# A change to a kernel

A Trainium2 kernel in Tile for eight cores. Each change is traced through the code before it is run; then its result is given, and at the end why.

## The inputs

From the reference program:

~~~python
kernel_name = 'mk_adaln_d1_jaxref_r8_39fba8'
~~~

The reference program's inputs, by name, type and shape, before any split over the cores:

~~~text
L0_attn_x: bfloat16 [1, 2048, 128]
L0_attn_W_attn: bfloat16 [128, 384]
L0_attn_b_attn: bfloat16 [384]
L0_attn_W_proj: bfloat16 [128, 128]
L0_attn_b_proj: bfloat16 [128]
L0_ffn_router_w: bfloat16 [8, 128]
L0_ffn_w1: bfloat16 [8, 512, 128]
L0_ffn_w2: bfloat16 [8, 128, 512]
L0_ffn_expert_scale: bfloat16 [8]
L0_c: bfloat16 [1, 128]
L0_wmod: bfloat16 [128, 768]
~~~

## The kernel

This version passes the check below. Lines that stand in the diff are not repeated here, as marked.

~~~python
import numpy as np
import ml_dtypes
import concourse.bass as bass
import concourse.tile as tile
from concourse import mybir
BF = mybir.dt.bfloat16
F16 = mybir.dt.float16
F32 = mybir.dt.float32
I32 = mybir.dt.int32
U32 = mybir.dt.uint32
ALU = mybir.AluOpType
ACT = mybir.ActivationFunctionType
ENG = mybir.EngineType
T = 2048
NT = 256
NB = 16
H = 16
E = 8
FT = 4
EPS = 1e-5
BIG = 30000.0
def input_shard_spec():
    return {}
def _bf(a):
    return np.ascontiguousarray(a).astype(ml_dtypes.bfloat16)
def _tables():
    p = np.arange(128)
    s = np.arange(128)
    mask = np.zeros((8, 128, 128), np.float16)
    for i in range(8):
        for jl in range(16):
            mask[i, (p % 64) == jl, :] = np.where(s > 8 * jl + i, -BIG, 0.0)
    tq = np.ones((8, 3, NT), np.float16)
    for i in range(8):
        tq[i, 1, :] = -(8 * np.arange(NT) + i)
    cst = np.zeros((128, 128 + 64), np.float16)
    cst[:, 0:128] = np.eye(128)
    for jl in range(16):
        for m in range(4):
            cst[(p % 64) == jl, 128 + 16 * m + jl] = 1.0
    sk = np.ones((2, T), np.float16)
    sk[0] = np.arange(T)
    aux = np.zeros((2, 2, 2, 128), np.float32)
    for rp in range(2):
        for half in range(2):
            r = 2 * rp + half
            aux[0, 0, rp, 64 * half + 32] = 2.0 ** (-4 * r)
            aux[0, 1, rp, 64 * half + 33] = 2.0 ** (-4 * r)
            aux[1, 0, rp, 64 * half + 32] = 1.0
            aux[1, 1, rp, 64 * half + 33] = 1.0
    f32 = np.zeros((128, 12), np.float32)
    for m in range(4):
        q = p % 64
        f32[(q < 32) & (q // 8 == m), m] = 8 ** -0.5
        f32[(q == 32) | (q == 33), m] = 2.0 ** (-(m + 1))
    f32[:, 4:12] = np.arange(8)
    return mask, tq, cst, sk, _bf(aux), f32
def bank_tasks(a, b):
    segs = []
    for kb in range(NB):
        ja = max(a, 16 * kb)
# ... lines 62 to 82 stand in the diff
    x = ins["L0_attn_x"]
    out = outs[0]
    tmask, ttq, tcst, tsk, taux, tf32 = _tables()
    dMask = nc.inline_tensor(tmask, name="tabMask")
    dTq = nc.inline_tensor(ttq, name="tabTq")
    dCst = nc.inline_tensor(tcst, name="tabCst")
    dSk = nc.inline_tensor(tsk, name="tabSk")
    dAux = nc.inline_tensor(taux, name="tabAux")
    dF32 = nc.inline_tensor(tf32, name="tabF32")
    pid = nc.sync.partition_id()
    TILES = [(0, 128), (128, 192), (192, 256)]
    with (
        tc.sbuf_pool(name="w", bufs=1) as W,
        tc.sbuf_pool(name="pp", bufs=3) as PP,
# ... lines 97 to 103 stand in the diff
        def psm(shape, dt, name):
            return PM.tile(shape, dt, tag="m", name=name)
        xf = x[0]
# ... lines 107 to 127 stand in the diff
        nc.gpsimd.dma_start(out=auxl[34:35, 1].rearrange("o r (h c) -> o r h c", h=2)[:, :, :, 0:32],
# ... lines 129 to 150 stand in the diff
        nc.gpsimd.dma_start(out=rw[:], in_=ins["L0_ffn_router_w"][:, :])
        esb = W.tile([128, E], BF, name="esb")
        nc.gpsimd.dma_start(out=esb[:], in_=ins["L0_ffn_expert_scale"].rearrange("(o c) -> o c", o=1).broadcast_to([128, E]))
        w1T = W.tile([128, E, 512], BF, name="w1T")
        w2T = W.tile([128, FT, E, 128], BF, name="w2T")
# ... lines 156 to 267 stand in the diff
        xrB = W.tile([64, 2, 128], F32, name="xrB")
        w2g = W.tile([128, FT, E, 128], BF, name="w2g")
        rwT = W.tile([128, 8], F32, name="rwT")
        id32 = W.tile([128, 128], F32, name="id32")
        def prep_steps():
            scb = W.tile([128, 128], BF, name="scb")
            nc.vector.tensor_copy(scb[:], sc[:].to_broadcast([128, 128]))
            nc.gpsimd.tensor_copy(id32[:], id16)
            idb = W.tile([8, 8], BF, name="idb")
# ... lines 277 to 283 stand in the diff
            gs = W.tile([128, 2, 128], F32, name="gs")
            nc.vector.tensor_copy(gs[:], gp[:])
            g1 = W.tile([128, 2, 128], F32, name="g1")
            nc.gpsimd.tensor_scalar(g1[:], gs[:], 0.0, 2.0, ALU.is_ge, ALU.mult)
            nc.gpsimd.tensor_scalar(g1[:], g1[:], -1.0, None, ALU.add)
            g2 = W.tile([128, 2, 128], F32, name="g2")
            nc.gpsimd.tensor_tensor(g2[:], gs[:], g1[:], ALU.mult)
# ... lines 291 to 297 stand in the diff
            bpp = psm([128, 128], F32, "bpp")
            nc.tensor.matmul(bpp[:], bvb[:], Wp[:], start=True, stop=True)
            bt = W.tile([128, 128], F32, name="bt")
            nc.vector.tensor_tensor(bt[:], bpp[:], bpb[:], ALU.add)
            nc.gpsimd.tensor_tensor(bt[:], bt[:], gg[:, 0, :], ALU.mult)
            nc.gpsimd.tensor_tensor(xrA[:], xo[:, 0, :], bt[:], ALU.add)
# ... lines 304 to 310 stand in the diff
        mineB = W.tile([64, 2, 128], BF, name="mineB")
        def qk(hs):
            task, rp = hs["task"], hs["rp"]
            S = PS.tile([128, 2, 512], F32, tag="s", name="S")
            hs["S"] = S
            off = 0
            for si, (kb, ja, nn) in enumerate(task["segs"]):
                jd = ja - 16 * kb
                for half in range(2):
                    pr = slice(64 * half, 64 * half + 64)
                    nc.tensor.matmul(S[:, half, off:off + 4 * nn], KT[pr, rp, 128 * kb:128 * kb + 128], Qt[pr, rp, :, ja:ja + nn],
                                     start=(si == 0), stop=(jd >= 16), skip_group_check=True)
                if jd < 16:
                    w = 16 - jd
                    for half in range(2):
                        pr = slice(64 * half, 64 * half + 64)
                        nc.tensor.matmul(S[:, half, off:off + 4 * nn].rearrange("p (m j) -> p m j", m=4)[:, :, 0:w], mskt[pr, :], oneh[pr, :, jd:16],
                                         start=False, stop=True, skip_group_check=True)
                off += 4 * nn
            task["tot"] = off
        def ex(hs):
            task, rp = hs["task"], hs["rp"]
            if rp == 0:
                task["P"] = PP.tile([128, 4, 512], BF, tag="p", name="P")
            n = task["tot"]
            nc.scalar.activation(task["P"][:, 2 * rp:2 * rp + 2, 0:n], hs["S"][:, :, 0:n], ACT.Exp)
        def av(task):
            off = 0
            O, a = task["O"], task["a"]
            for (kb, ja, nn) in task["segs"]:
                for m in range(4):
                    for r in range(4):
                        nc.tensor.matmul(O[32 * r:32 * r + 9, m, ja - a:ja - a + nn], Vt[:, kb, 4 * r + m, :], task["P"][:, r, off + m * nn:off + m * nn + nn],
                                         start=(task["first"] and kb == task["segs"][0][0] and m == 0),
                                         stop=(task["last"] and kb == task["segs"][-1][0] and m == 3), skip_group_check=True)
                off += 4 * nn
# ... lines 347 to 435 stand in the diff
                for q in range(ge):
                    e = ge * g + q
                    if e == E - 1:
                        na = mine
# ... lines 440 to 537 stand in the diff
            ib = cc.remote_dma_broadcast_einops(everyB[:], mineB[:], remote_sem=rb, repeat="R p t f -> S p R t f")
            cc.wait_inc(ra, ia, acquire=[everyA[:]])
            cc.wait_inc(rb, ib, acquire=[everyB[:]])
        nc.sync.dma_start(out=out[0, 0:1024, :].rearrange("(p i) c -> p i c", i=8), in_=everyA[:])
        for u in range(2):
            (nc.scalar if u else nc.sync).dma_start(out=out[0, 1024 + 512 * u:1536 + 512 * u, :].rearrange("(p i) c -> p i c", i=8), in_=everyB[:, :, u, :])
~~~

## The check

Each version is built for the chip and then run in the instruction-level simulator with its race detector on. The run must end, and the outputs must be finite and agree with the reference within bounds. A version can fail by a data race, a semaphore race, a deadlock, NaN or inf, wrong values, a read of memory that it has not written, or a refusal by the build. The simulator fills memory that was never written with NaN and refuses most reads of bytes that still belong to an earlier tile. Tile gives a tile its slot at its first write; tiles of one tag take their slots in the order in which the code first writes them, while other ready work may be reordered; a deadlock over slots is found when the kernel is built.

## Change 1, to the kernel above

~~~diff
--- before.py
+++ after.py
@@ -62,21 +62,11 @@
         if ja < b:
             segs.append((kb, ja, b - ja))
     out = []
-    i, k = 0, len(segs) - 1
-    while i <= k:
-        cap = 128
-        cur = [segs[i]]
-        used = segs[i][2]
-        i += 1
-        while i <= k and used + segs[i][2] <= cap:
-            cur.append(segs[i])
-            used += segs[i][2]
-            i += 1
-        while k >= i and used + segs[k][2] <= cap:
-            cur.append(segs[k])
-            used += segs[k][2]
-            k -= 1
-        out.append(cur)
+    for sg in segs:
+        if out and sum(u[2] for u in out[-1]) + sg[2] <= 128:
+            out[-1].append(sg)
+        else:
+            out.append([sg])
     return out
 def kernel(tc, ins, outs):
     nc = tc.nc
@@ -97,7 +87,7 @@
         tc.sbuf_pool(name="wk", bufs=2) as WK,
         tc.psum_pool(name="ps", bufs=2) as PS,
         tc.psum_pool(name="po", bufs=1) as PO,
-        tc.psum_pool(name="pm", bufs=2) as PM,
+        tc.psum_pool(name="pm", bufs=3) as PM,
         nc.allow_non_contiguous_dma(reason="small"),
         nc.allow_low_precision(reason="fp16"),
     ):
@@ -107,21 +97,37 @@
         xn = W.tile([128, NB, 128], BF, name="xn")
         def load_x(eng, c):
             eng.dma_start(out=xn[:, 4 * c:4 * c + 4, :], in_=xf[512 * c:512 * c + 512, :].rearrange("(b p) c -> p b c", p=128))
+        eps0 = W.tile([128, 1], F32, name="eps0")
+        nc.vector.memset(eps0[:], 0.0)
+        eps1 = W.tile([128, 1], F32, name="eps1")
+        nc.scalar.activation(eps1[:], eps0[:], ACT.Exp)
         xo = W.tile([128, 2, 128], BF, name="xo")
         xview = xf.rearrange("(t p i) c -> i p t c", t=2, p=128, i=8)
+        load_x(nc.scalar, 0)
+        nc.sync.dma_start(out=xo[:], in_=xview[bass.ds(pid, 1)].rearrange("o p t c -> (o p) t c"))
         cT = W.tile([128, 1], BF, name="cT")
         nc.scalar.dma_start(out=cT[:], in_=ins["L0_c"].rearrange("o c -> c o"))
-        load_x(nc.sync, 0)
         wm = W.tile([128, 768], BF, name="wm")
         nc.scalar.dma_start(out=wm[:], in_=ins["L0_wmod"][:, :])
-        nc.sync.dma_start(out=xo[:], in_=xview[bass.ds(pid, 1)].rearrange("o p t c -> (o p) t c"))
         Wa = W.tile([128, 384], BF, name="Wa")
         nc.scalar.dma_start(out=Wa[:], in_=ins["L0_attn_W_attn"][:, :])
-        load_x(nc.sync, 1)
         cst = W.tile([128, 192], F16, name="cst")
         nc.gpsimd.dma_start(out=cst[:], in_=dCst[:, :])
         id16 = cst[:, 0:128]
         oneh = cst[:, 128:192].rearrange("p (m j) -> p m j", m=4)
+        tqt = W.tile([35, NT], F16, name="tqt")
+        nc.sync.dma_start(out=tqt[32:35, :], in_=dTq[bass.ds(pid, 1)].rearrange("o r j -> (o r) j"))
+        cf = W.tile([128, 12], F32, name="cf")
+        nc.scalar.dma_start(out=cf[:], in_=dF32[:, :])
+        hm = cf[:, 0:4]
+        io8 = cf[:, 4:12]
+        load_x(nc.sync, 1)
+        mskt = W.tile([128, 128], F16, name="mskt")
+        nc.sync.dma_start(out=mskt[:], in_=dMask[bass.ds(pid, 1)].rearrange("o p s -> (o p) s"))
+        load_x(nc.sync, 2)
+        load_x(nc.sync, 3)
+        xo2 = W.tile([64, 2, 128], BF, name="xo2")
+        nc.sync.dma_start(out=xo2[:], in_=xf.rearrange("(t u p i) c -> i t p u c", t=2, u=2, p=64, i=8)[bass.ds(pid, 1), 1].rearrange("o p u c -> (o p) u c"))
         auxl = W.tile([35, 2, 2, 128], BF, name="auxl")
         nc.gpsimd.memset(auxl[:], 0.0)
         nc.gpsimd.dma_start(out=auxl[32:34], in_=dAux[:, :, :, :].rearrange("q k r m -> k q r m"))
@@ -129,22 +135,16 @@
                             in_=ins["L0_attn_b_attn"][0:128].rearrange("(o r h c) -> o r h c", o=1, r=2, h=2))
         skt = W.tile([34, T], F16, name="skt")
         nc.gpsimd.dma_start(out=skt[32:34, :], in_=dSk[:, :])
-        tqt = W.tile([35, NT], F16, name="tqt")
-        nc.sync.dma_start(out=tqt[32:35, :], in_=dTq[bass.ds(pid, 1)].rearrange("o r j -> (o r) j"))
-        mskt = W.tile([128, 128], F16, name="mskt")
-        nc.sync.dma_start(out=mskt[:], in_=dMask[bass.ds(pid, 1)].rearrange("o p s -> (o p) s"))
-        cf = W.tile([128, 12], F32, name="cf")
-        nc.scalar.dma_start(out=cf[:], in_=dF32[:, :])
-        hm = cf[:, 0:4]
-        io8 = cf[:, 4:12]
-        load_x(nc.sync, 2)
-        load_x(nc.sync, 3)
-        xo2 = W.tile([64, 2, 128], BF, name="xo2")
-        nc.sync.dma_start(out=xo2[:], in_=xf.rearrange("(t u p i) c -> i t p u c", t=2, u=2, p=64, i=8)[bass.ds(pid, 1), 1].rearrange("o p u c -> (o p) u c"))
+        Wqk = W.tile([128, 2, 2, 2, 64], BF, name="Wqk")
+        nc.gpsimd.memset(Wqk[:], 0.0)
+        for q in range(2):
+            nc.gpsimd.tensor_copy(Wqk[:, q, :, :, 0:32], Wa[:, 128 * q:128 * q + 128].rearrange("p (r h c) -> p r h c", r=2, h=2))
         Wp = W.tile([128, 128], BF, name="Wp")
         nc.gpsimd.dma_start(out=Wp[:], in_=ins["L0_attn_W_proj"][:, :])
         bvc = W.tile([128, 1], BF, name="bvc")
         nc.gpsimd.dma_start(out=bvc[:], in_=ins["L0_attn_b_attn"][256:384].rearrange("(c o) -> c o", o=1))
+        Vt = W.tile([128, NB, H, 9], F16, name="Vt")
+        nc.gpsimd.memset(Vt[:, :, :, 8:9], 1.0)
         bpb = W.tile([128, 128], BF, name="bpb")
         nc.gpsimd.dma_start(out=bpb[:], in_=ins["L0_attn_b_proj"].rearrange("(o c) -> o c", o=1).broadcast_to([128, 128]))
         rw = W.tile([8, 128], BF, name="rw")
@@ -156,112 +156,188 @@
         nc.sync.dma_start_transpose(out=w1T[:].rearrange("p e f -> p (e f)"), in_=ins["L0_ffn_w1"].rearrange("e f d -> (e f) d"))
         nc.sync.dma_start_transpose(out=w2T[:].rearrange("p t e d -> p t (e d)"), in_=ins["L0_ffn_w2"].rearrange("e d f -> (e d) f"))
         OA = PO.tile([128, 4, 128], F32, name="OA")
-        OB = PO.tile([128, 4, 128], F32, name="OB")
         nc.vector.memset(OA[:], 0.0)
-        nc.vector.memset(OB[:], 0.0)
-        epst = W.tile([128, 1], F32, name="epst")
-        nc.vector.memset(epst[:], EPS)
-        Vt = W.tile([128, NB, H, 9], F16, name="Vt")
-        nc.gpsimd.memset(Vt[:, :, :, 8:9], 1.0)
-        Wqk = W.tile([128, 2, 2, 2, 64], BF, name="Wqk")
-        nc.gpsimd.memset(Wqk[:], 0.0)
-        for q in range(2):
-            nc.gpsimd.tensor_copy(Wqk[:, q, :, :, 0:32], Wa[:, 128 * q:128 * q + 128].rearrange("p (r h c) -> p r h c", r=2, h=2))
-        ec = W.tile([128, 1], F32, name="ec")
-        nc.scalar.activation(ec[:], cT[:], ACT.Exp, scale=-1.0)
-        ec1 = W.tile([128, 1], F32, name="ec1")
-        nc.vector.tensor_scalar(ec1[:], ec[:], 1.0, None, ALU.add)
-        rc = W.tile([128, 1], F32, name="rc")
-        nc.vector.reciprocal(rc[:], ec1[:])
-        sc = W.tile([128, 1], BF, name="sc")
-        nc.vector.tensor_tensor(sc[:], rc[:], cT[:], ALU.mult)
-        mp = psm([128, 8], F32, "mp")
-        for k in (0, 1, 3, 4):
-            nc.tensor.matmul(mp[:, k:k + 1], wm[:, 128 * k:128 * k + 128], sc[:], start=True, stop=True)
-        mod = W.tile([128, 6], F32, name="mod")
-        nc.vector.tensor_copy(mod[:, 0:2], mp[:, 0:2])
-        nc.vector.tensor_copy(mod[:, 3:5], mp[:, 3:5])
-        ca1 = W.tile([128, 2], F32, name="ca1")
-        nc.vector.tensor_scalar(ca1[:, 0:1], mod[:, 1:2], 1.0, None, ALU.add)
-        nc.vector.tensor_scalar(ca1[:, 1:2], mod[:, 4:5], 1.0, None, ALU.add)
         NS = NB + 2
+        IDX_O = (0, 5)
+        def kidx(kb):
+            return 1 + kb if kb < 4 else 2 + kb
         bn = W.tile([128, NS, 6], F32, name="bn")
-        dd = W.tile([128, NS], F32, name="dd")
-        mm = W.tile([128, NS], F32, name="mm")
-        d2 = W.tile([128, NS], F32, name="d2")
-        vv = W.tile([128, NS], F32, name="vv")
-        mean = W.tile([128, NS], F32, name="mean")
-        lnv = W.tile([128, NS], F32, name="lnv")
-        rs = W.tile([128, NS], F32, name="rs")
+        sv = {k: W.tile([128, NS], F32, name="sv" + k) for k in ("dd", "mm", "d2", "vv", "mean", "a0", "b0", "c0", "a1", "b1", "rs")}
+        ii = W.tile([128, NS], I32, name="svi")
+        yi = W.tile([128, NS], I32, name="svy")
         xh = W.tile([128, NS, 128], F16, name="xh")
         def src(b):
-            return xo[:, b, :] if b < 2 else xn[:, b - 2, :]
-        def stats(lo, hi):
-            for b in range(lo, hi):
-                nc.vector.bn_stats(bn[:, b, :], src(b))
-            g = slice(lo, hi)
-            nc.vector.tensor_tensor(dd[:, g], bn[:, g, 1], bn[:, g, 4], ALU.subtract)
-            nc.vector.tensor_tensor(mm[:, g], bn[:, g, 2], bn[:, g, 5], ALU.add)
-            nc.vector.tensor_tensor(d2[:, g], dd[:, g], dd[:, g], ALU.mult)
-            nc.vector.scalar_tensor_tensor(mean[:, g], dd[:, g], 0.5, bn[:, g, 4], ALU.mult, ALU.add)
-            nc.vector.scalar_tensor_tensor(vv[:, g], d2[:, g], 32.0, mm[:, g], ALU.mult, ALU.add)
-            nc.scalar.activation(lnv[:, g], vv[:, g], ACT.Ln, scale=1.0 / 128, bias=epst[:])
-            nc.scalar.activation(rs[:, g], lnv[:, g], ACT.Exp, scale=-0.5)
+            if b in IDX_O:
+                return xo[:, IDX_O.index(b), :]
+            return xn[:, b - 1 if b < 5 else b - 2, :]
+        def bstat(b):
+            nc.vector.bn_stats(bn[:, b, :], src(b))
+        def stats_ops(g):
+            V = nc.vector
+            t = {k: v[:, g] for k, v in sv.items()}
+            V.tensor_tensor(t["dd"], bn[:, g, 1], bn[:, g, 4], ALU.subtract)
+            V.scalar_tensor_tensor(t["mm"], bn[:, g, 2], 128 * EPS, bn[:, g, 5], ALU.add, ALU.add)
+            yield
+            V.tensor_tensor(t["d2"], t["dd"], t["dd"], ALU.mult)
+            V.scalar_tensor_tensor(t["mean"], t["dd"], 0.5, bn[:, g, 4], ALU.mult, ALU.add)
+            yield
+            V.scalar_tensor_tensor(t["vv"], t["d2"], 32.0, t["mm"], ALU.mult, ALU.add)
+            yield
+            V.tensor_scalar(ii[:, g], t["vv"].bitcast(I32), 1, None, ALU.logical_shift_right)
+            yield
+            V.tensor_scalar(yi[:, g], ii[:, g], -1.0, float(0x5F3759DF), ALU.mult, ALU.add)
+            yield
+            y0 = yi[:, g].bitcast(F32)
+            V.tensor_tensor(t["a0"], y0, y0, ALU.mult)
+            yield
+            V.scalar_tensor_tensor(t["b0"], t["a0"], -0.5, t["vv"], ALU.mult, ALU.mult)
+            yield
+            V.scalar_tensor_tensor(t["c0"], t["b0"], 1.5, y0, ALU.add, ALU.mult)
+            yield
+            V.tensor_tensor(t["a1"], t["c0"], t["c0"], ALU.mult)
+            yield
+            q = float(np.sqrt(128.0))
+            V.scalar_tensor_tensor(t["b1"], t["a1"], -0.5 * q, t["vv"], ALU.mult, ALU.mult)
+            yield
+            V.scalar_tensor_tensor(t["rs"], t["b1"], 1.5 * q, t["c0"], ALU.add, ALU.mult)
+            yield
         def norm(eng, b):
-            eng.tensor_scalar(xh[:, b, :], src(b), mean[:, b:b + 1], rs[:, b:b + 1], ALU.subtract, ALU.mult)
+            eng.tensor_scalar(xh[:, b, :], src(b), sv["mean"][:, b:b + 1], sv["rs"][:, b:b + 1], ALU.subtract, ALU.mult)
         hT = W.tile([128, T], F16, name="hT")
         hTo = W.tile([128, NT], F16, name="hTo")
         KT = W.tile([128, 2, T], F16, name="KT")
         Qt = W.tile([128, 2, 4, NT], F16, name="Qt")
-        def kv_steps(c, acts):
+        ec1 = W.tile([128, 1], F32, name="ec1")
+        rc = W.tile([128, 1], F32, name="rc")
+        sc = W.tile([128, 1], BF, name="sc")
+        ec = W.tile([128, 1], F32, name="ec")
+        mod = W.tile([128, 6], F32, name="mod")
+        ca1 = W.tile([128, 2], F32, name="ca1")
+        def kaux(kp, rp, s):
+            nc.tensor.matmul(kp, auxl[32:34, 0, rp, :], skt[32:34, s], start=True, stop=False, skip_group_check=True)
+        def kmain(kp, rp, s):
+            nc.tensor.matmul(kp, Wqk[:, 1, rp].rearrange("p h c -> p (h c)"), hT[:, s], start=False, stop=True, skip_group_check=True)
+        def vproj(b0, nb, eng):
+            vp = psm([128, nb, 128], F32, f"vp{b0}")
+            for u in range(nb):
+                b = b0 + u
+                nc.tensor.matmul(vp[:, u, :], hT[:, 128 * b:128 * b + 128], Wa[:, 256:384], start=True, stop=True)
+            ov = Vt[:, b0:b0 + nb, :, 0:8].rearrange("p b h d -> p (b h) d")
+            iv = vp[:].rearrange("p b (h d) -> p (b h) d", d=8)
+            if eng is nc.scalar:
+                nc.scalar.copy(ov, iv)
+            else:
+                eng.tensor_copy(ov, iv)
+        def qaux(qp, rp, t):
+            nc.tensor.matmul(qp, auxl[32:35, 1, rp, :], tqt[32:35, 128 * t:128 * t + 128], start=True, stop=False)
+        def qmain(qp, rp, t):
+            nc.tensor.matmul(qp, Wqk[:, 0, rp].rearrange("p h c -> p (h c)"), hTo[:, 128 * t:128 * t + 128], start=False, stop=True)
+        def qevac(qp, rp, t):
+            nc.vector.tensor_tensor(Qt[:, rp, :, 128 * t:128 * t + 128], qp.unsqueeze(1).to_broadcast([128, 4, 128]), hm.unsqueeze(2).to_broadcast([128, 4, 128]), ALU.mult)
+        with tc.manual_schedule(engines={ENG.PE, ENG.Activation, ENG.DVE}):
+            nc.scalar.activation(ec[:], cT[:], ACT.Exp, scale=-1.0)
+            for b in (1, 2, 3, 4):
+                bstat(b)
+            nc.vector.tensor_scalar(ec1[:], ec[:], 1.0, None, ALU.add)
+            bstat(0)
+            nc.vector.reciprocal(rc[:], ec1[:])
+            so = stats_ops(slice(0, 5))
+            next(so)
+            nc.vector.tensor_tensor(sc[:], rc[:], cT[:], ALU.mult)
+            next(so)
+            qp = PS.tile([128, 2, 2, 128], F32, tag="s", name="qp")
+            kp0 = PS.tile([128, 2, 512], F32, tag="s", name="kp0")
+            mp = psm([128, 8], F32, "mp")
+            for k in (0, 1, 3, 4):
+                nc.tensor.matmul(mp[:, k:k + 1], wm[:, 128 * k:128 * k + 128], sc[:], start=True, stop=True)
+            kaux(kp0[:, 0, :], 0, slice(0, 512))
+            kaux(kp0[:, 1, :], 1, slice(0, 512))
+            next(so)
+            next(so)
+            next(so)
+            nc.vector.tensor_copy(mod[:, 0:2], mp[:, 0:2])
+            next(so)
+            nc.vector.tensor_copy(mod[:, 3:5], mp[:, 3:5])
+            next(so)
+            nc.vector.tensor_scalar(ca1[:, 0:1], mod[:, 1:2], 1.0, None, ALU.add)
+            next(so)
+            nc.vector.tensor_scalar(ca1[:, 1:2], mod[:, 4:5], 1.0, None, ALU.add)
+            for _ in so:
+                pass
+            for b in (0, 1, 2, 3, 4):
+                norm(nc.vector, b)
+            otp = psm([128, NT], F16, "otp")
+            tp = psm([128, 512], F16, "tp0")
+            nc.tensor.transpose(otp[:, 0:128], xh[:, 0, :], id16)
+            nc.scalar.activation(hTo[:, 0:128], otp[:, 0:128], ACT.Identity, scale=ca1[:, 0:1], bias=mod[:, 0:1])
+            for u in range(4):
+                nc.tensor.transpose(tp[:, 128 * u:128 * u + 128], xh[:, 1 + u, :], id16)
+                if u == 1:
+                    for rp in range(2):
+                        qaux(qp[:, rp, 0, :], rp, 0)
+                        qmain(qp[:, rp, 0, :], rp, 0)
+                    nc.scalar.activation(hT[:, 0:256], tp[:, 0:256], ACT.Identity, scale=ca1[:, 0:1], bias=mod[:, 0:1])
+            qevac(qp[:, 0, 0, :], 0, 0)
+            nc.scalar.activation(hT[:, 256:512], tp[:, 256:512], ACT.Identity, scale=ca1[:, 0:1], bias=mod[:, 0:1])
+            kmain(kp0[:, 0, 0:256], 0, slice(0, 256))
+            kmain(kp0[:, 1, 0:256], 1, slice(0, 256))
+            nc.scalar.copy(KT[:, 0, 0:256], kp0[:, 0, 0:256])
+            qevac(qp[:, 1, 0, :], 1, 0)
+            nc.scalar.copy(KT[:, 1, 0:256], kp0[:, 1, 0:256])
+            kmain(kp0[:, 0, 256:512], 0, slice(256, 512))
+            kmain(kp0[:, 1, 256:512], 1, slice(256, 512))
+            nc.vector.tensor_copy(KT[:, :, 256:512], kp0[:, :, 256:512])
+            vproj(0, 4, nc.vector)
+        def kv_steps(c):
             tp = psm([128, 512], F16, f"tp{c}")
             for u in range(4):
-                nc.tensor.transpose(tp[:, 128 * u:128 * u + 128], xh[:, 2 + 4 * c + u, :], id16)
+                nc.tensor.transpose(tp[:, 128 * u:128 * u + 128], xh[:, kidx(4 * c + u), :], id16)
             s = slice(512 * c, 512 * c + 512)
             nc.vector.tensor_scalar(hT[:, s], tp[:], ca1[:, 0:1], mod[:, 0:1], ALU.mult, ALU.add)
-            yield
+            yield 2
             for rp in range(2):
                 kp = psm([128, 512], F32, f"kp{c}{rp}")
-                nc.tensor.matmul(kp[:], Wqk[:, 1, rp].rearrange("p h c -> p (h c)"), hT[:, s], start=True, stop=False)
-                nc.tensor.matmul(kp[:], auxl[32:34, 0, rp, :], skt[32:34, s], start=False, stop=True)
-                if acts and rp == 1:
-                    nc.scalar.copy(KT[:, rp, s], kp[:])
-                else:
-                    nc.vector.tensor_copy(KT[:, rp, s], kp[:])
-                yield
-            vp = psm([128, 4, 128], F32, f"vp{c}")
-            for u in range(4):
-                b = 4 * c + u
-                nc.tensor.matmul(vp[:, u, :], hT[:, 128 * b:128 * b + 128], Wa[:, 256:384], start=True, stop=True)
-            ov = Vt[:, 4 * c:4 * c + 4, :, 0:8].rearrange("p b h d -> p (b h) d")
-            iv = vp[:].rearrange("p b (h d) -> p (b h) d", d=8)
-            if acts:
-                nc.scalar.copy(ov, iv)
-            else:
-                nc.vector.tensor_copy(ov, iv)
-            yield
-        stats(0, 6)
-        for b in (1, 0, 2, 3, 4, 5):
-            norm(nc.vector, b)
-        otp = psm([128, NT], F16, "otp")
-        for t in (1, 0):
-            nc.tensor.transpose(otp[:, 128 * t:128 * t + 128], xh[:, t, :], id16)
-        nc.scalar.activation(hTo[:], otp[:], ACT.Identity, scale=ca1[:, 0:1], bias=mod[:, 0:1])
-        qp = PS.tile([128, 2, NT], F32, tag="s", name="qp")
-        for rp in range(2):
-            nc.tensor.matmul(qp[:, rp, :], Wqk[:, 0, rp].rearrange("p h c -> p (h c)"), hTo[:], start=True, stop=False)
-            nc.tensor.matmul(qp[:, rp, :], auxl[32:35, 1, rp, :], tqt[32:35, :], start=False, stop=True)
-        for _ in kv_steps(0, True):
-            pass
-        for t in (1, 0):
+                kaux(kp[:], rp, s)
+                kmain(kp[:], rp, s)
+                nc.vector.tensor_copy(KT[:, rp, s], kp[:])
+                yield 1
+            vproj(4 * c, 4, nc.vector)
+            yield 1
+        def early_steps():
+            for b in range(6, 10):
+                bstat(b)
+            for _ in stats_ops(slice(6, 10)):
+                pass
+            for b in range(6, 8):
+                norm(nc.vector, b)
+            for b in range(8, 10):
+                norm(nc.gpsimd, b)
+            bstat(5)
+            for b in range(10, NS):
+                bstat(b)
+            yield 3
+            yield from kv_steps(1)
+            for _ in stats_ops(slice(5, 6)):
+                pass
+            for _ in stats_ops(slice(10, NS)):
+                pass
+            norm(nc.vector, 5)
+            for b in range(10, NS):
+                norm(nc.gpsimd if b % 3 == 0 else nc.vector, b)
+            yield 3
+            otp = psm([128, 128], F16, "otp1")
+            nc.tensor.transpose(otp[:], xh[:, 5, :], id16)
+            nc.vector.tensor_scalar(hTo[:, 128:256], otp[:], ca1[:, 0:1], mod[:, 0:1], ALU.mult, ALU.add)
+            yield 1
+            qp = psm([128, 2, 128], F32, "qp1")
             for rp in range(2):
-                j = slice(128 * t, 128 * t + 128)
-                nc.vector.tensor_tensor(Qt[:, rp, :, j], qp[:, rp, j].unsqueeze(1).to_broadcast([128, 4, 128]), hm.unsqueeze(2).to_broadcast([128, 4, 128]), ALU.mult)
-        stats(6, NS)
-        dmy = W.tile([128, 1], F32, name="dmy")
-        nc.scalar.activation(dmy[:], rs[:, NS - 1:NS], ACT.Tanh)
-        for b in range(6, NS):
-            norm(nc.gpsimd, b)
+                qaux(qp[:, rp, :], rp, 1)
+                qmain(qp[:, rp, :], rp, 1)
+            for rp in range(2):
+                qevac(qp[:, rp, :], rp, 1)
+            yield 1
+            yield from kv_steps(2)
+            yield from kv_steps(3)
         gg = W.tile([128, 2, 128], F32, name="gg")
         Wpg = W.tile([128, 128], F16, name="Wpg")
         xrA = W.tile([128, 128], F32, name="xrA")
@@ -277,7 +353,7 @@
             nc.vector.tensor_copy(idb[:], cst[0:8, 0:8])
             bvb = W.tile([128, 128], F16, name="bvb")
             nc.vector.tensor_copy(bvb[:], bvc[:].to_broadcast([128, 128]))
-            yield
+            yield 1
             gp = psm([128, 2, 128], F32, "gp")
             nc.tensor.matmul(gp[:, 0, :], scb[:], wm[:, 256:384], start=True, stop=True)
             nc.tensor.matmul(gp[:, 1, :], scb[:], wm[:, 640:768], start=True, stop=True)
@@ -291,7 +367,7 @@
             nc.gpsimd.tensor_scalar(g2[:], g2[:], 0.25, None, ALU.max)
             nc.gpsimd.tensor_tensor(gg[:], g2[:], g1[:], ALU.mult)
             nc.gpsimd.tensor_tensor(Wpg[:], Wp[:], gg[:, 0, :], ALU.mult)
-            yield
+            yield 1
             rwp = psm([128, 8], BF, "rwp")
             nc.tensor.transpose(rwp[:], rw[:], idb[:])
             nc.vector.tensor_copy(rwT[:], rwp[:])
@@ -304,7 +380,7 @@
             nc.gpsimd.tensor_tensor(xrB[:], xo2[:], bt[0:64, :].unsqueeze(1).to_broadcast([64, 2, 128]), ALU.add)
             nc.gpsimd.tensor_tensor(w2g[:].rearrange("p t e d -> p (t e) d"), w2T[:].rearrange("p t e d -> p (t e) d"),
                                     gg[:, 1, :].unsqueeze(1).to_broadcast([128, FT * E, 128]), ALU.mult)
-            yield
+            yield 1
         everyA = W.tile([128, 8, 128], BF, name="everyA")
         everyB = W.tile([64, 8, 2, 128], BF, name="everyB")
         mineA = W.tile([128, 128], BF, name="mineA")
@@ -347,89 +423,97 @@
         def tasks_of(k):
             a, b = TILES[k]
             lst = bank_tasks(a, b)
-            O = (OA, OB, OA)[k]
+            O = OA
             return [dict(segs=s, O=O, a=a, tile=k, first=(i == 0), last=(i == len(lst) - 1)) for i, s in enumerate(lst)]
-        def post_steps(k, zp=None, final=False):
+        lock = []
+        def post_steps(k, final=False):
             a, b = TILES[k]
             n = b - a
-            O = (OA, OB, OA)[k]
             nm = f"t{k}"
+            V = nc.vector
             xr = xrA[:] if k == 0 else xrB[:, k - 1, :]
             mine = mineA[:] if k == 0 else mineB[:, k - 1, :]
             Os = W.tile([128, 4, n], F32, name=nm + "Os")
             if final:
-                nc.vector.tensor_copy(Os[:, 0:2, :], O[:, 0:2, 0:n])
-                nc.scalar.copy(Os[:, 2:4, :], O[:, 2:4, 0:n])
+                V.tensor_copy(Os[:, 0:2, :], OA[:, 0:2, 0:n])
+                nc.scalar.copy(Os[:, 2:4, :], OA[:, 2:4, 0:n])
             else:
-                nc.vector.tensor_copy(Os[:], O[:, :, 0:n])
-            yield
+                V.tensor_copy(Os[:], OA[:, :, 0:n])
+            yield 2
             OT = psm([n, 4, 4, 32], F32, nm + "OT")
             for m in range(4):
                 nc.tensor.transpose(OT[:, m, :, :].rearrange("p r c -> p (r c)"), Os[:, m, :], id32[:])
             rec = W.tile([n, 4, 4], F32, name=nm + "rec")
-            nc.vector.reciprocal(rec[:], OT[:, :, :, 8])
+            V.reciprocal(rec[:], OT[:, :, :, 8])
             Y = W.tile([n, 4, 4, 8], F16, name=nm + "Y")
-            nc.vector.tensor_tensor(Y[:].rearrange("p r m d -> p m r d"), OT[:, :, :, 0:8], rec[:].unsqueeze(3).to_broadcast([n, 4, 4, 8]), ALU.mult)
-            yield
+            V.tensor_tensor(Y[:].rearrange("p r m d -> p m r d"), OT[:, :, :, 0:8], rec[:].unsqueeze(3).to_broadcast([n, 4, 4, 8]), ALU.mult)
+            yield 2
             yp = psm([128, n], F16, nm + "yp")
             nc.tensor.transpose(yp[:], Y[:].rearrange("p r m d -> p (r m d)"), cst[0:n, 0:n])
             yT = W.tile([128, n], F16, name=nm + "yT")
-            nc.vector.tensor_copy(yT[:], yp[:])
-            yield
+            V.tensor_copy(yT[:], yp[:])
+            yield 1
             ap_ = psm([n, 128], F32, nm + "ap")
             nc.tensor.matmul(ap_[:], yT[:], Wpg[:], start=True, stop=True)
             x1 = W.tile([n, 128], F32, name=nm + "x1")
-            nc.vector.tensor_tensor(x1[:], ap_[:], xr, ALU.add)
+            V.tensor_tensor(x1[:], ap_[:], xr, ALU.add)
             b6 = W.tile([n, 6], F32, name=nm + "b6")
-            nc.vector.bn_stats(b6[:], x1[:])
+            V.bn_stats(b6[:], x1[:])
             mv = W.tile([n, 2], F32, name=nm + "mv")
-            nc.vector.bn_aggr(mv[:], b6[:])
+            V.bn_aggr(mv[:], b6[:])
             v2 = W.tile([n, 1], F32, name=nm + "v2")
-            nc.vector.tensor_scalar(v2[:], mv[:, 1:2], EPS, None, ALU.add)
-            yield
+            V.tensor_scalar(v2[:], mv[:, 1:2], EPS, None, ALU.add)
+            yield 1
             ii = W.tile([n, 1], I32, name=nm + "ni")
-            nc.vector.tensor_scalar(ii[:], v2[:].bitcast(I32), 1, None, ALU.logical_shift_right)
+            V.tensor_scalar(ii[:], v2[:].bitcast(I32), 1, None, ALU.logical_shift_right)
             yi = W.tile([n, 1], I32, name=nm + "ny")
-            nc.vector.tensor_scalar(yi[:], ii[:], -1.0, float(0x5F3759DF), ALU.mult, ALU.add)
+            V.tensor_scalar(yi[:], ii[:], -1.0, float(0x5F3759DF), ALU.mult, ALU.add)
             y_ = yi[:].bitcast(F32)
             for it in range(2):
                 t1 = W.tile([n, 1], F32, name=nm + f"na{it}")
-                nc.vector.tensor_tensor(t1[:], y_, y_, ALU.mult)
+                V.tensor_tensor(t1[:], y_, y_, ALU.mult)
                 t2 = W.tile([n, 1], F32, name=nm + f"nb{it}")
-                nc.vector.scalar_tensor_tensor(t2[:], t1[:], -0.5, v2[:], ALU.mult, ALU.mult)
+                V.scalar_tensor_tensor(t2[:], t1[:], -0.5, v2[:], ALU.mult, ALU.mult)
+                yield 1
                 y2 = W.tile([n, 1], F32, name=nm + f"nc{it}")
-                nc.vector.scalar_tensor_tensor(y2[:], t2[:], 1.5, y_, ALU.add, ALU.mult)
+                V.scalar_tensor_tensor(y2[:], t2[:], 1.5, y_, ALU.add, ALU.mult)
                 y_ = y2[:]
-                yield
             xq = W.tile([n, 128], F32, name=nm + "xq")
-            nc.vector.tensor_scalar(xq[:], x1[:], mv[:, 0:1], y_, ALU.subtract, ALU.mult)
-            yield
+            V.tensor_scalar(xq[:], x1[:], mv[:, 0:1], y_, ALU.subtract, ALU.mult)
+            yield 2
             hp = psm([128, n], F32, nm + "hp")
             nc.tensor.transpose(hp[:], xq[:], id32[0:n, 0:n])
             hB = W.tile([128, n], BF, name=nm + "hB")
-            nc.vector.tensor_scalar(hB[:], hp[:], ca1[:, 1:2], mod[:, 3:4], ALU.mult, ALU.add)
             hF = W.tile([128, n], F32, name=nm + "hF")
-            nc.vector.tensor_scalar(hF[:], hp[:], ca1[:, 1:2], mod[:, 3:4], ALU.mult, ALU.add)
-            yield
+            V.tensor_scalar(hB[:], hp[:], ca1[:, 1:2], mod[:, 3:4], ALU.mult, ALU.add)
+            if final:
+                nc.scalar.activation(hF[:], hp[:], ACT.Identity, scale=ca1[:, 1:2], bias=mod[:, 3:4])
+            else:
+                V.tensor_scalar(hF[:], hp[:], ca1[:, 1:2], mod[:, 3:4], ALU.mult, ALU.add)
+            yield 2
             ge = 512 // (4 * n)
             NG = E // ge
-            pool_z = zp if zp is not None else PM
-            ztag = "s" if zp is not None else "m"
+            st = {"acc": x1[:], "z": {}, "hh": {}}
             def zmm(g):
-                z = pool_z.tile([128, ge, FT, n], F32, tag=ztag, name=nm + "z")
+                z = PS.tile([128, 512], F32, tag="s", name=nm + "z") if final else psm([128, 512], F32, nm + "z")
+                st["z"][g] = z
+                zz = z[:].rearrange("p (g f t) -> p g f t", g=ge, f=FT)
                 for q in range(ge):
                     for f in range(FT):
-                        nc.tensor.matmul(z[:, q, f, :], w1T[:, ge * g + q, 128 * f:128 * f + 128], hB[:], start=True, stop=True)
-                return z
-            def act(z):
-                th = WK.tile([128, ge, FT, n], BF, tag="th", name=nm + "th")
+                        nc.tensor.matmul(zz[:, q, f, :], w1T[:, ge * g + q, 128 * f:128 * f + 128], hB[:], start=True, stop=True)
+            def act(g):
+                z = st["z"][g]
+                th = WK.tile([128, 512], BF, tag="th", name=nm + "th")
                 nc.scalar.activation(th[:], z[:], ACT.Tanh, scale=0.5)
                 hh = WK.tile([128, ge, FT, n], BF, tag="hh", name=nm + "hh")
-                nc.vector.scalar_tensor_tensor(hh[:].rearrange("p g f t -> p (g f t)"), th[:].rearrange("p g f t -> p (g f t)"), 1.0, z[:].rearrange("p g f t -> p (g f t)"), ALU.add, ALU.mult)
-                return hh
-            st = {"acc": x1[:]}
-            def ymm(g, hh):
-                y = psm([n, ge, 128], F32, nm + "y")
+                V.scalar_tensor_tensor(hh[:].rearrange("p g f t -> p (g f t)"), th[:], 1.0, z[:], ALU.add, ALU.mult)
+                st["hh"][g] = hh
+            def ymm(g):
+                hh = st["hh"][g]
+                if final:
+                    y = psm([n, ge, 128], F32, nm + "y")[:]
+                else:
+                    y = st["z"][g][0:n, 0:128 * ge].rearrange("p (g c) -> p g c", g=ge)
                 for q in range(ge):
                     for f in range(FT):
                         nc.tensor.matmul(y[:, q, :], hh[:, q, f, :], w2g[:, f, ge * g + q, :], start=(f == 0), stop=(f == FT - 1))
@@ -440,98 +524,105 @@
                     else:
                         na_t = W.tile([n, 128], F32, name=nm + f"acc{e}")
                         na = na_t[:]
-                    nc.vector.scalar_tensor_tensor(na, y[:, q, :], cb[:, e:e + 1], st["acc"], ALU.mult, ALU.add)
+                    V.scalar_tensor_tensor(na, y[:, q, :], cb[:, e:e + 1], st["acc"], ALU.mult, ALU.add)
                     st["acc"] = na
             lp = psm([n, 8], F32, nm + "lp")
+            if final:
+                zmm(0)
             nc.tensor.matmul(lp[:], hF[:], rwT[:], start=True, stop=True)
             if final:
-                zq = [zmm(0), zmm(1)]
+                zmm(1)
+                act(0)
             L = W.tile([n, 8], F32, name=nm + "L")
-            nc.vector.tensor_copy(L[:], lp[:])
+            V.tensor_copy(L[:], lp[:])
             m8 = W.tile([n, 8], F32, name=nm + "m8")
-            nc.vector.max(m8[:], L[:])
+            V.max(m8[:], L[:])
             nm1 = W.tile([n, 1], F32, name=nm + "nm1")
-            nc.vector.tensor_scalar(nm1[:], m8[:, 0:1], -1.0, None, ALU.mult)
+            V.tensor_scalar(nm1[:], m8[:, 0:1], -1.0, None, ALU.mult)
             ix = W.tile([n, 8], U32, name=nm + "ix")
-            nc.vector.max_index(ix[:], m8[:], L[:])
+            V.max_index(ix[:], m8[:], L[:])
             ixf = W.tile([n, 2], F32, name=nm + "ixf")
-            nc.vector.tensor_copy(ixf[:], ix[:, 0:2])
-            yield
+            V.tensor_copy(ixf[:], ix[:, 0:2])
+            yield 2
             ee = W.tile([n, 8], F32, name=nm + "ee")
             Z = W.tile([n, 1], F32, name=nm + "Z")
             nc.scalar.activation(ee[:], m8[:], ACT.Exp, bias=nm1[:], accum_out=Z[:])
             rz = W.tile([n, 1], F32, name=nm + "rz")
-            nc.vector.reciprocal(rz[:], Z[:])
+            V.reciprocal(rz[:], Z[:])
             de = W.tile([n, 1], F32, name=nm + "de")
-            nc.vector.tensor_scalar(de[:], ee[:, 1:2], 1.0, rz[:], ALU.subtract, ALU.mult)
-            if final:
-                hq = [act(zq[0])]
-            yield
+            V.tensor_scalar(de[:], ee[:, 1:2], 1.0, rz[:], ALU.subtract, ALU.mult)
+            yield 2
             eg = W.tile([n, 1], F32, name=nm + "eg")
             nc.scalar.activation(eg[:], de[:], ACT.Exp)
             if final:
-                hq.append(act(zq[1]))
+                act(1)
             eg1 = W.tile([n, 1], F32, name=nm + "eg1")
-            nc.vector.tensor_scalar(eg1[:], eg[:], 1.0, None, ALU.add)
+            V.tensor_scalar(eg1[:], eg[:], 1.0, None, ALU.add)
             tw = W.tile([n, 2], F32, name=nm + "tw")
-            nc.vector.reciprocal(tw[:, 0:1], eg1[:])
-            nc.vector.tensor_tensor(tw[:, 1:2], tw[:, 0:1], eg[:], ALU.mult)
+            V.reciprocal(tw[:, 0:1], eg1[:])
+            V.tensor_tensor(tw[:, 1:2], tw[:, 0:1], eg[:], ALU.mult)
             c1 = W.tile([n, 8], F32, name=nm + "c1")
-            nc.vector.tensor_scalar(c1[:], io8[0:n], ixf[:, 0:1], tw[:, 0:1], ALU.is_equal, ALU.mult)
+            V.tensor_scalar(c1[:], io8[0:n], ixf[:, 0:1], tw[:, 0:1], ALU.is_equal, ALU.mult)
             c2 = W.tile([n, 8], F32, name=nm + "c2")
-            nc.vector.tensor_scalar(c2[:], io8[0:n], ixf[:, 1:2], tw[:, 1:2], ALU.is_equal, ALU.mult)
+            V.tensor_scalar(c2[:], io8[0:n], ixf[:, 1:2], tw[:, 1:2], ALU.is_equal, ALU.mult)
             c3 = W.tile([n, 8], F32, name=nm + "c3")
-            nc.vector.tensor_tensor(c3[:], c1[:], c2[:], ALU.add)
+            V.tensor_tensor(c3[:], c1[:], c2[:], ALU.add)
             cb = W.tile([n, 8], F32, name=nm + "cb")
-            nc.vector.scalar_tensor_tensor(cb[:], c3[:], 0.5, esb[0:n], ALU.mult, ALU.mult)
+            V.scalar_tensor_tensor(cb[:], c3[:], 0.5, esb[0:n], ALU.mult, ALU.mult)
             if final:
                 for g in range(NG):
+                    ymm(g)
                     if g + 2 < NG:
-                        zq.append(zmm(g + 2))
-                    ymm(g, hq[g])
-                    if g + 2 < NG:
-                        hq.append(act(zq[g + 2]))
-            else:
-                z = zmm(0)
-                yield
-                for g in range(NG):
-                    hh = act(z)
-                    yield
-                    ymm(g, hh)
-                    if g + 1 < NG:
-                        z = zmm(g + 1)
-                    yield
-            yield
-        tA, tB, tC = tasks_of(0), tasks_of(1), tasks_of(2)
-        seq = tB[0:2] + tA + tB[2:] + tC
+                        zmm(g + 2)
+                        act(g + 2)
+                yield 1
+                return
+            while lock and lock[0] != k:
+                yield 1
+            lock.append(k)
+            slots = {}
+            for g in range(NG):
+                slots.setdefault(2 * g, []).append((zmm, g))
+                slots.setdefault(2 * g + 2, []).insert(0, (act, g))
+                slots.setdefault(2 * g + 3, []).insert(0, (ymm, g))
+            for t in range(max(slots) + 1):
+                for f, g in slots.get(t, []):
+                    f(g)
+                yield 1
+            lock.pop()
+        seq = tasks_of(0) + tasks_of(1) + tasks_of(2)
         halves = [dict(task=t, rp=rp) for t in seq for rp in range(2)]
-        bg = []
-        def bgstep():
-            while bg:
-                try:
-                    next(bg[0])
-                    return
-                except StopIteration:
-                    bg.pop(0)
-        bg.extend([kv_steps(1, False), prep_steps(), kv_steps(2, False), kv_steps(3, False)])
-        with tc.manual_schedule(engines={ENG.PE, ENG.Activation}):
+        streams = []
+        def start(gen, slot):
+            streams.append([gen, slot])
+        def bgstep(slot):
+            for st in list(streams):
+                if st[1] <= slot:
+                    try:
+                        st[1] = slot + next(st[0])
+                    except StopIteration:
+                        streams.remove(st)
+        start(early_steps(), 0)
+        start(prep_steps(), 1)
+        with tc.manual_schedule(engines={ENG.PE, ENG.Activation, ENG.DVE}):
             qk(halves[0])
             qk(halves[1])
+            pend = None
             for i, hs in enumerate(halves):
                 ex(hs)
                 if i + 2 < len(halves):
-                    need = max(s[0] for s in halves[i + 2]["task"]["segs"])
                     qk(halves[i + 2])
                 if hs["rp"] == 1:
                     t = hs["task"]
                     av(t)
                     if t["last"] and t["tile"] < 2:
-                        bg.append(post_steps(t["tile"]))
-                bgstep()
-            while bg:
-                bgstep()
-            for _ in post_steps(2, zp=PS, final=True):
-                pass
+                        start(post_steps(t["tile"]), i)
+                bgstep(i)
+            i = len(halves)
+            start(post_steps(2, final=True), i)
+            while streams:
+                bgstep(i)
+                i += 1
         with tc.collective(replica_groups=[list(range(8))], shared_outs=[everyA[:], everyB[:]], sems=2) as cc:
             ra, rb = cc.sems
             ia = cc.remote_dma_broadcast_einops(everyA[:], mineA[:], remote_sem=ra, repeat="R p f -> S p R f")
~~~

### Trace

1. The diff, hunk by hunk.
   - `bank_tasks`: packing becomes sequential greedy with the same cap of 128.
   - `PM` goes from 2 to 3 buffers.
   - Loads are reordered, and `eps0`/`eps1` are added.
   - `OB` goes, so `OA` serves all three tiles. `Wqk` and `Vt` move earlier.
   - Statistics use an integer seed plus Newton steps. `xh` is renumbered: 0 and 5 for `xo`, the rest through `kidx`.
   - A manual block covers PE, Activation and DVE for the first chunk and for query tile 0.
   - `kv_steps` and `early_steps` yield slot distances. `early_steps` writes `Qt` columns 128:256.
   - `post_steps` gets a lock, and `y` reuses `z`.
   - The driver becomes `streams` with slots, and `seq` becomes tile 0, 1, 2 in order.

2. PSUM space. An `S` tile is 2*512*4 = 4096 bytes, two banks, and two of them take four. `OA` takes one and `PM` three, eight in all. `qp` and `kp0` use tag "s", so they take no further space. Closed by the bank count in the Trainium skill's PSUM page.

3. `bank_tasks` by hand.
   - Tile (0,128): lengths 128,112,96,80,64,48,32,16. The result is [128],[112],[96],[80],[64,48],[32,16], six tasks (80+64=144 splits, 64+48=112 joins, 112+32=144 splits).
   - Tile (128,192): nine of 64, then 48,32,16. This gives pairs kb 0-1 up to 6-7, then 8-9 and 10-11, six tasks.
   - Tile (192,256): eight tasks, ending 12-13 and 14-15.
   - That makes 20 tasks and 40 halves. Halves 0 to 11 are tile 0, 12 to 23 tile 1, 24 to 39 tile 2. No task exceeds 4*128 = 512 columns.

4. Is `OA` overwritten before it is saved? After `av(t)` of a last task, `start(post_steps(t["tile"]), i)` is followed by `bgstep(i)`, which runs the first step at once: `V.tensor_copy(Os[:], OA[:, :, 0:n])`. The next `av` comes two trips later in the code, so the write after the read is tracked. The `start` flag at m == 0 clears the bank in each quadrant, and later columns overwrite. Rows 9 to 31 keep the memset zero. No fault.

5. First manual block. `src(b)` gives `xn` 0 to 3 for b = 1..4 and `xo[:, 0]` for b = 0, all normalised before the transposes. `kaux` starts each bank of `kp0` over 512 columns and `kmain` adds to halves of it, with no other start in that bank. In `qp` both `rp` share one bank, but the first pair is finished before the second `qaux` clears the bits. `mp` is read out before `vp0`, the fourth tag "m" tile, needs a slot. This block writes `KT` chunk 0, `Vt` chunk 0 and `Qt` columns 0:128 only.

6. Are the later chunks of `KT` written before `qk` reads them? `bgstep` sets `st[1] = slot + next(st[0])`, so the early stream runs as follows:
   - slot 0: statistics, `yield 3`, next at 3
   - slot 3: chunk 1 transposes, `yield 2`, next at 5
   - slot 5: `KT` rp 0, next at 6
   - slot 6: `KT` rp 1, next at 7
   - slot 7: `vproj`, next at 8
   - slot 8: remaining statistics and norms, `yield 3`, next at 11
   - slot 11: `otp1` and `hTo[:, 128:256]`, next at 12
   - slot 12: `qp1` and `qevac(qp[:, rp, :], rp, 1)`, next at 13

   Task 4 (kb 4-5) is halves 8 and 9, emitted at i = 6 and i = 7. Rp 0 was written at slot 5 and rp 1 at slot 6, both before. `av` of task 4 is at i = 9, after slot 7. Chunk 1 is in time by one slot.

7. Is `Qt` for tile 1 in time by the same clock? Half 12 is task 6, the first of tile 1, rp 0, with segments kb 0 and 1, ja = 128, nn = 64. It is emitted by `qk(halves[i + 2])` at i = 10, and its moving operand is `Qt[pr, rp, :, 128:192]`. The only writer of `Qt` columns 128:256 is the `qevac` with t = 1 in `early_steps`, emitted at slot 12. Half 13 is emitted at i = 11, also earlier. Even half 14, at i = 12, precedes `bgstep(12)` within its trip.

8. Could reordering rescue it? The block is `manual_schedule` over PE, Activation and DVE, so PE and DVE follow code order. The dependency is also recorded as write after read: `qevac` waits for `qk`, not the reverse. `hTo[:, 128:256]` itself is produced only at slot 11. The read at i = 10 therefore meets bytes nobody wrote, on every schedule.

9. What do those bytes hold? `Qt` is one `W` tile with bufs=1 and its own name, first written in columns 0:128, so it has its slot and shares no bytes with an earlier tile. Its columns 128:192 are never-written memory, filled with NaN. The matmul puts NaN into `S`, `ACT.Exp` carries it to `P`, `av` into `OA`, and `post_steps(1)` on towards `mineB` and `everyB`. The read is not of another tile's data, so the refusal for stale bytes does not apply.

10. Does the build stop earlier on slots? In the background `z` tiles cross yields: `zmm(g)` at 2g, `act` at 2g+2, `ymm` at 2g+3, so at most two are live. The lock admits one tile at a time, leaving a third "m" slot for tiles that are written and read within one step. Tile 0 starts at slot 11, takes the lock at 27 and ends its last step at 44. Tile 1 starts at 23, waits, and runs its lock from 45 to 54. The final tile starts at 40, reaches `act(0)` at 52 after `ymm(2)` of tile 1, and `act(1)` at 56. The two `hh` slots suffice: `hh` of the final tile plus one of tile 1. No cycle is found.

11. Remaining operands. The new `tensor_scalar` and `scalar_tensor_tensor` calls in `stats_ops` take SBUF statistics, and the GpSimd norms read SBUF only. `hF` on ScalarE reads PSUM with pointer scale and bias, which that engine allows. Chunk 2 runs from slot 13 and chunk 3 follows it. Chunk 2 is first needed at i = 18: transposes at 13, rp 0 at 15, rp 1 at 16, `vproj` at 17, in time. Chunk 3 is first needed at i = 34, and its steps run from 18 to 22, in time.

12. Weighing. Space, slots, `OA` reuse and the `KT` chunks close. The one fault is certain: `qk` of halves 12 to 14 reads `Qt` columns 128:192 before `qevac` of t = 1 is issued. The bytes are in a live tile and were never written, so the fault should show as NaN in the scores. An unwritten-read report is the nearest alternative label for the same defect.

Verdict before the run: it produces NaN or inf (chance of passing: 4 in 100).

### Result

The version read memory that it had not written, or went out of bounds.

~~~text
concourse.bass_interp.WorkerFailure: Worker process crashed during simulation: 1 (exit code 1), 2 (exit code 1), 3 (exit code 1), 4 (exit code 1), 5 (exit code 1), 6 (exit code 1), 7 (exit code 1), 8 (exit code 1)
Worker 1 raised RuntimeError: Attempt to read data for sbuf tensor Qt_187 (id: 47) accessed memory that's uninitialized
(The other workers' errors are in this exception's `raised`, and on stderr.)
~~~

## Trying a fix

Step 7 found this fault. The message's `Qt_187` is its `Qt`, read unwritten because `qevac` for t = 1 sits at slot 12. It must run by `bgstep(9)`, and the two `yield 3` distances in `early_steps` put it there too late; shortening both moves it to 9.

~~~diff
--- before.py
+++ after.py
@@ -316,5 +316,5 @@
             for b in range(10, NS):
                 bstat(b)
-            yield 3
+            yield 2
             yield from kv_steps(1)
             for _ in stats_ops(slice(5, 6)):
@@ -325,5 +325,5 @@
             for b in range(10, NS):
                 norm(nc.gpsimd if b % 3 == 0 else nc.vector, b)
-            yield 3
+            yield 1
             otp = psm([128, 128], F16, "otp1")
             nc.tensor.transpose(otp[:], xh[:, 5, :], id16)
~~~

The stream now runs at slots 0, 2, 4, 5, 6, 7, 8 and 9, so `qevac` for t = 1 precedes `qk(halves[12])` at i = 10. `KT` chunks 1, 2 and 3 move earlier and stay in time. No tile is added, and each "m" tile moved is still consumed within its step. The remaining risk is a fault after tile 0 that the crash hid, in the values. Chance of passing: 87 in 100.

The patched version passed the check.

The run confirms that `qevac` for t = 1 now precedes its first reader, and that the later slots and values pass; it was not run on a chip. The patch cures the fault and gives up one slot of spacing before chunk 1 and two before `otp1`. The two distances were not tested apart; by the count, the first alone would put `qevac` at slot 11 and the second alone at slot 10, both after the `qk` of half 12. Another place, not run: set the second distance to 1 and drop the `yield 1` after `hTo[:, 128:256]`, which also gives slot 9.

## Why change 1 failed

The rule comes from the message: a matmul's read of memory that no instruction has written stops the run, even inside a tile that already has its slot. Tile orders a read behind writes that the code has emitted before it, not behind one emitted later.

Before the change, the loop `for t in (1, 0)` wrote both halves of the queries before `qk(halves[0])`, so no slot distance mattered to them.

A chip would be harmed too (not run), since by this code order halves 12 to 14 of tile 1 would compute with leftover SBUF bytes as their queries.

The trace in hindsight. The trace's cause was right, but not the way it shows: its verdict named NaN. Step 7 decided it, and step 8 excluded rescue by reordering.

False are step 9, "The matmul puts NaN into `S`", and step 12, "the fault should show as NaN in the scores": the simulator stopped at the uninitialized read, so no NaN went on. On recount these hold: 20 tasks, 40 halves, resumes at 8, 11 and 12, lock spans 27 to 44 and 45 to 54.

That the failing version got to simulation settles the doubt of step 10: the build found no slot cycle. The patched version, with the same lock and tiles, ran to its end.

To carry over. When background generators are given slot distances or the tiles are reordered, set the slot of each producer against the trip where its first reader is emitted: the prefetching `qk(halves[i + 2])` for `Qt` and `KT`, and `av(t)` for `Vt`. A matmul's certain read of never-written bytes is stopped by this simulator at the read, before any NaN spreads.
